# A change to a kernel

A Trainium2 kernel in raw Bass. Each change is traced through the code before it is run; then its result is given, and at the end why.

## The inputs

From the reference program:

~~~python
kernel_name = 'mk_seq_postln_d1_jaxref_r4_4f130a'
~~~

The reference program's inputs, by name, type and shape:

~~~text
L0_attn_x: float32 [4, 512, 1024]
L0_attn_wq: float32 [1024, 1024]
L0_attn_wk: float32 [1024, 256]
L0_attn_wv: float32 [1024, 256]
L0_attn_wo: float32 [1024, 1024]
L0_ffn_gate_t: int32 [3584, 1024]
L0_ffn_up_t: int32 [3584, 1024]
L0_ffn_down_t: int32 [1024, 3584]
L0_ffn_gate_s: float32 [3584]
L0_ffn_up_s: float32 [3584]
L0_ffn_down_s: float32 [1024]
~~~

## The kernel

This version passes the check below. Parts that the changes do not touch are left out, as marked.

~~~python
import collections
import itertools
from contextlib import ExitStack
import numpy as np
import concourse.bass as bass
from concourse import mybir
from concourse.alu_op_type import AluOpType as ALU
F32, F16, BF16, I32 = mybir.dt.float32, mybir.dt.float16, mybir.dt.bfloat16, mybir.dt.int32
ACT = mybir.ActivationFunctionType
P = 128
B, S, D = 4, 512, 1024
NH, NKV, HD = 32, 8, 32
REP = NH // NKV
FF = 3584
KD = D // P
NT = S // P
TILES = B * NT
HALF = 512
UH = 8
UNITS = NH // UH
NU = B * UNITS
UG = UH // REP
FC = FF // P
# ... lines 24 to 38 left out
ROW_HEADS = (4, 2, 1, 1)
ROW_USES = [(i, h) for i in range(NT) for h in range(0, UH, ROW_HEADS[i])]
OUT_SLOTS = (4, 5, 7, 8, 9, 11, 12, 13, 14, 14, 15, 15)
NROW = len(ROW_USES)
KEY_HEADS = (1, 1, 2, 4)
KEY_USES = [(G, j, h) for G in range(UG) for j in reversed(range(NT)) for h in range(0, REP, KEY_HEADS[j])]
NKEY = len(KEY_USES)
# ... lines 46 to 52 stand in the diff
NNAT = 2
FIRST = (("x", 0, 0), ("wq", 0, 0), ("wq", 0, 1), ("wkv", 0, 0), ("wkv", 0, 1), ("wkv", 0, 2), ("wkv", 0, 3), ("x", 0, 1), ("x", 0, 2), ("x", 0, 3), ("wq", 1, 0), ("wq", 1, 1))
NFIRST = len(FIRST)
PE, SC, VE, PO, SY = "PE", "ACT", "DVE", "POOL", "SP"
PASSES = 2
PT = TILES // PASSES
PAIRS = PT // 2
NF = FC // 2
ROUNDS = PASSES * NF
USES = 2 * ROUNDS
ND = 6
PLAIN = 2 * (ND - 1)
DOWN_ROUNDS = [list(range(p * NF + 2 * d, p * NF + (2 * d + 2 if d < ND - 1 else NF))) for p in range(PASSES) for d in range(ND)]
DOWN_OF = {r: q for q, rounds in enumerate(DOWN_ROUNDS) for r in rounds}
A_FORMS = {"A11": 0, "A12": 1, "S3": 2, "A22": 3, "S1": 4, "S2": 5, "S4": 6}
B_FORMS = {"B11": 0, "B21": 1, "T1": 2, "T2": 3, "B22": 4, "T3": 5, "T4": 6}
PRODUCTS = [("P", False, "A11", "B11"), ("Y", False, "A12", "B21"), ("Z", False, "S1", "T1"), ("P", True, "S2", "T2"),
            ("Z", True, "S4", "B22"), ("P", True, "S3", "T3"), ("P", True, "A22", "T4")]
NPR = len(PRODUCTS)
def bank_set(use):
    return use % 2 if use > 3 else 0
PRODUCT_ORDER = [(use, i) for use in range(USES) for i in range(NPR)]
for use in range(4, USES - 1):
    if use != 2 * NF - 1:
        at = PRODUCT_ORDER.index((use, NPR - 1))
        PRODUCT_ORDER[at:at + 2] = reversed(PRODUCT_ORDER[at:at + 2])
PRODUCT_N = {which: n + 1 for n, which in enumerate(PRODUCT_ORDER)}
BLOCKS = [(0, 0), (0, 1), (1, 1), (1, 0)]
DOWN_PRODUCTS = [(False, "A11", "B11", (0, 0)), (False, "S1", "T1", (1, 1)), (True, "S2", "T2", (0, 1)), (True, "S4", "B22", (0, 1)),
                 (True, "S3", "T3", (1, 1)), (False, "A12", "B21", (0, 0)), (True, "A22", "T4", (1, 0))]
DOWN_B = {"B11": 0, "T3": 1, "B21": 2, "B22": 3, "T1": 4, "T2": 5, "T4": 6}
DOWN_MADE = ["T1", "T3", "T2", "T4"]
# ... lines 85 to 99 stand in the diff
    return 2 * pair + odd, half
def down_before(q, m):
    earlier = [w for w in DOWNS[:DOWN_N[q, m]] if w[0] // ND == q // ND and down_block(*w) == down_block(q, m)]
    return earlier[-1] if earlier else None
DOWN_BEFORE = {which: down_before(*which) for which in DOWNS}
DOWN_LAST = {q: (q, m) for q, m in DOWNS}
def done_with(q, i):
# ... lines 107 to 113 stand in the diff
class Waits:
    def __init__(self, engine):
        self.engine, self.passed = engine, {}
    def wait_ge(self, sem, n):
        if n > self.passed.get(id(sem), 0):
            self.passed[id(sem)] = n
            self.engine.wait_ge(sem, n)
class Plan:
    def __init__(self):
        self.pieces, self.order, self.norms = {}, {e: [] for e in (PE, SC, VE, PO, SY)}, []
    def put(self, engine, rank, us, *name, after=(), takes=None, frees=None, lands=HOP, moves=0.0):
        assert name not in self.pieces, name
        self.pieces[name] = (engine, rank, us, after, takes, frees, lands, moves)
    def close(self):
        left, then = {}, collections.defaultdict(list)
# ... lines 129 to 133 left out
        may = {name: 0.0 for name in self.pieces}
# ... lines 135 to 141 left out
        for _ in self.pieces:
# ... lines 143 to 158 left out
            _, _, us, _, takes, frees, lands, moves = self.pieces[name]
# ... lines 160 to 177 left out
    def nth(self, engine, *kinds):
        chosen = [(k, w) for k, w in self.order[engine] if k in kinds]
        return {(k, *w): i + 1 for i, (k, w) in enumerate(chosen)}
def attention_plan(plan):
    put = plan.put
# ... lines 183 to 195 left out
    for n, (what, b, j) in enumerate(loads):
        at = ranks[what, b, j]
        before = n - 2 if n >= NFIRST + 2 else NFIRST - 1 if what == "wo" else -1
# ... lines 199 to 212 left out
        at = len(items) // 2
# ... lines 214 to 225 left out
    for n, (at, long, (what, w, t)) in enumerate(groups):
# ... lines 227 to 247 left out
        one = ("k" if what == "kv" else "q", w, t)
# ... lines 249 to 257 left out
        old = w - QS if one[0] == "q" else UNITS * (w - 1) - 1
        put(SY, end + 4, .4, "stack", *one, moves=TURN_MOVES, after=[("nat_lo", *one)] + (
            [("score_k", old, *KEY_USES[-1])] if old >= 0 else []))
    for u in range(NU):
        b, _ = units(u)
        at = SLOT * (u - 1) - 10.0
        for n, (i, h) in enumerate(ROW_USES):
            before = [("row_max", u, *ROW_USES[n - 2])] if n > 1 else [("row_max", u - 1, *ROW_USES[n - 2])] if u else []
            cols = ROW_HEADS[i] * (i + 2) * P
# ... lines 267 to 278 left out
    for m, (u, G, j, h) in enumerate(keys):
        b, _ = units(u)
        q = u * UG + G
        last, old = divmod(q - 1, UG), divmod(q - 2, UG)
        at = SLOT * (u + (m % NKEY) / NKEY)
        cols = KEY_HEADS[j] * (S - j * P)
        one = (u, G, j, h)
# ... lines 286 to 308 left out
    put = plan.put
# ... lines 310 to 319 left out
    for form in MADE[2:] if odd else MADE[:2]:
        n = MADE.index(form)
        at = end + 7 + 2 * n
        before = (pair, MADE[n - 1]) if n else (pair - 1, MADE[-1])
# ... lines 324 to 328 left out
                "T1": [("norm", tile), ("x1_lo", pair, "B21")], "T3": [("x1_form", pair, "T1"), ("x1_store", tile)],
# ... lines 330 to 336 left out
    put = plan.put
# ... lines 338 to 343 left out
def ffn_plan(plan):
    put = plan.put
    one = 8 * .216
    start = SLOT * NU + 6.0
    outputs = [("proj", "out", TILES - 1, 1, KD - 1)]
    over = outputs + [("xF_store", p, MADE[-1]) for p in range(TILES // 2)] + [("x1_store", t) for t in range(TILES)]
    scores = [("score_k", NU - 1, *KEY_USES[-1])]
    attention = [("pv", NU - 1, UG - 1, 0), ("sums", NU - 1, UG - 1)]
    clock, use_at, down_at = start, {}, {}
    left = list(DOWNS)
    for n in range(ROUNDS):
# ... lines 355 to 364 stand in the diff
    def ended(use, i):
        return ("product", use // 2, use % 2, i)
    for use in range(USES):
        n, w = divmod(use, 2)
        at = use_at[use]
# ... lines 370 to 376 stand in the diff
            if i == 0 and old is not None:
                after.append(("hidden" if old % 2 else "silu", old // 2, 3))
            elif i == 1 and old is not None:
                after.append(("copy", *divmod(old, 2), 0))
            elif i == 2 and old is not None:
                after.append(("sum", *divmod(old, 2), 1))
# ... lines 383 to 385 left out
        old = [[], [], []]
# ... lines 387 to 411 left out
        at = {form: use_at[use] + (2.8, 7.4, 8.4, 10)[k] * one + .8 for k, form in enumerate(HID_PLAIN)}
        at.update(S3=at["A21"] + 1.5, S1=at["A22"] + 1.5, S2=at["A22"] + 3, S4=at["A12"] + 1.5)
        forms, old = hid_forms(n), room_after(n)
        room = [("down", *DOWN_LAST[old])] if old is not None else []
        room += ([("acc", *DOWN_LAST[old])] if n >= NF else []) + (outputs if n > 1 else [])
        for f, form in enumerate(forms):
            k = HID_PLAIN.index(form) if form in HID_PLAIN else None
            before = [("hid_lo", n, forms[f - 1])] if f else []
            if form in HID_MADE:
                made = {"S3": [("hidden", n, 1)], "S1": [("hidden", n, 2), ("hid_form", n, "S3")], "S2": [("hid_form", n, "S1")],
                        "S4": [("hid_form", n, "S2"), ("hidden", n, 3), ("hid_lo", n, "S3")]}[form]
                put(PO, at[form] - 1.4, 1.35, "hid_form", n, form, after=made)
            put(SC, at[form], .65, "hid_hi", n, form, after=[("hidden", n, k) if k is not None else ("hid_form", n, form)] + room + (
                [("hid_hi", n, forms[f - 1])] if f else []))
            put(VE, at[form] + .7, .75, "hid_lo", n, form, after=[("hid_hi", n, form)] + before)
    for d, (q, m) in enumerate(DOWNS):
        at = down_at[q, m]
# ... lines 429 to 453 stand in the diff
            normed(plan, TILES + tile, [("acc", q, m)], at + one + 1)
# ... lines 455 to 486 stand in the diff
        put(SY, at, .4, "xF_load", p, form, pair, moves=TURN_MOVES, after=[
            ("xF_store", p * PAIRS + pair, form), ("proj", "q", NU - 1, NT - 1, KD - 1)] + (
            [ended(2 * NF - 1, i)] if p else []) + ([("xF_load", *FORM_LOADS[m - FLIGHT])] if m >= FLIGHT else []))
def block_kernel(nc, xT, x, wq, wkv, wo, gateT, upT, downT, gate_s, up_s, down_s,
# ... lines 491 to 496 stand in the diff
    plan.put(PO, SLOT, 3.0, "bound", 0, 0, after=[("bound", 0)])
    plan.put(VE, SLOT, .8, "bound", 1, after=[("bound", 0, 0)])
    attention_plan(plan)
# ... lines 500 to 502 left out
    with ctx:
        def sem(name):
            return ctx.enter_context(nc.semaphore(name))
        def sb(where, name, shape, dt):
            return where.enter_context(nc.sbuf_tensor(name, [P, *shape], dt))
        bank = [ctx.enter_context(nc.psum_tensor(f"bank{i}", [P, HALF], F32)) for i in range(8)]
# ... lines 509 to 550 left out
        BB = ctx.enter_context(ExitStack())
        xF = sb(BB, "x1_forms", [PAIRS, NPR, KD * P], F16)
        gate_t = sb(BB, "gate_blocks", [4, HALF], F32)
        w_form = sb(BB, "weight_forms", [4, NPR, HALF], F16)
        w_page = [sb(BB, f"w_page{i}", [D], F32) for i in range(3)]
        up_t = sb(BB, "up_blocks", [3, HALF], F32)
        ring = [sb(BB, f"down_forms{i}", [3 * NPR * HALF], F16) for i in range(3)]
        hid_f = [r[:, 0:2 * NPR * HALF].rearrange("p (f a c) -> p f a c", f=NPR, a=2) for r in ring]
# ... lines 559 to 567 stand in the diff
        s_const, s_scale, s_set = sem("const_dma"), sem("scale_dma"), sem("const_set")
        s_first = [sem(f"first_page_dma{i}") for i in range(NFIRST)]
        s_page = [sem(f"page_dma{i}") for i in range(2)]
        s_hi, s_lo = sem("split_hi"), sem("split_lo")
        s_proj, s_proj_taken, s_v = sem("projected"), sem("projection_taken"), sem("v_copied")
        s_rot, s_add, s_nhi, s_nlo = sem("rotated"), sem("rope_added"), sem("nat_hi"), sem("nat_lo")
        s_stack = [sem(f"stack_dma{i}") for i in range(NNAT)]
        s_sq, s_max, s_part, s_mtr, s_mcopy = (
            sem("score_q"), sem("row_max"), sem("max_part"), sem("max_tr"), sem("max_copied"))
        s_mrow = [sem(f"max_row_dma{n}") for n in range(MROWS)]
        s_sk, s_exp, s_caus, s_pv = sem("score_k"), sem("exp"), sem("causal"), sem("pv")
        s_pre, s_sums = sem("presum"), sem("sums")
        s_scale_att, s_ahi, s_alo = sem("att_scaled"), sem("att_hi"), sem("att_lo")
        s_att = [sem(f"att_store_dma{i}") for i in range(2)]
        s_att_in = sem("att_load_dma")
        s_row = [sem(f"row_load_dma{i}") for i in range(2)]
        s_res, s_stat, s_newton, s_norm = sem("residual"), sem("norm_stat"), sem("newton"), sem("normed")
        s_x1 = [sem(f"x1_store_dma{i}") for i in range(2)]
        s_x1hi, s_x1lo = sem("x1_hi"), sem("x1_lo")
        s_x1f, s_xF = sem("x1_form"), sem("x1_form_store_dma")
        s_xF_in = [[sem(f"x1_form{i}_load_dma{pair}") for pair in range(PAIRS)] for i in range(NPR)]
        s_wpage = [sem(f"w_page_dma{i}") for i in range(3)]
# ... lines 590 to 595 stand in the diff
        s_last, s_half, s_out = sem("last_added"), sem("half_stats"), sem("out_dma")
        proj = [w for k, w in plan.order[PE] if k == "proj" and w[3] == KD - 1]
        proj_n = {w[:3]: n for n, w in enumerate(proj)}
        taken = plan.nth(VE, "rotate", "residual")
        row_n = {w: n for n, (k, w) in enumerate([p for p in plan.order[PE] if p[0] == "score_q"])}
        rot_n = {w: n for n, (k, w) in enumerate([p for p in plan.order[VE] if p[0] == "rotate"])}
        for engine, kind in ((PO, "rope_add"), (SC, "nat_hi"), (VE, "nat_lo"), (SY, "stack")):
# ... lines 603 to 605 left out
        for engine, kind in ((SC, "split_hi"), (VE, "split_lo")):
# ... lines 607 to 610 left out
        cast_n = plan.nth(SC, "w_cast")
# ... lines 612 to 615 left out
        for engine, kind in ((VE, "x1_lo"), (SY, "xF_store")):
# ... lines 617 to 623 left out
        def x1_form_of(pair, form):
            even, odd = row_of(2 * pair), row_of(2 * pair + 1)
            left, right = slice(0, HALF), slice(HALF, D)
# ... lines 627 to 644 left out
        def source_of(what, b, j):
            if what == "wkv":
                return wkv[j]
            if what == "wo":
                return wo[:, j:j + 1, :]
            return (xT if what == "x" else wq)[b, j]
# ... lines 651 to 663 stand in the diff
            old = room_after(n)
            if old is not None:
                on.wait_ge(s_down, DOWN_N[DOWN_LAST[old]] + 1)
            on.wait_ge(s_last, 2 * PT * (n // NF))
# ... lines 668 to 706 left out
        def tensor_program(e):
# ... lines 708 to 717 left out
            for kind, which in plan.order[PE]:
                if kind == "proj":
                    what, w, part, k = which
# ... lines 721 to 727 left out
                    if what == "out":
# ... lines 729 to 731 left out
                        dst, cols = bank[n % 2][:, :], slice(part * HALF, (part + 1) * HALF)
                        left, right = att, wo_p
                        rows = slice(0, P)
                    elif what == "q":
# ... lines 736 to 738 left out
                        dst, cols = bank[n % 2][:, 0:UH * HD], slice(g * UH * HD, (g + 1) * UH * HD)
                        left, right = xT_p, wq_p
                    else:
                        on.wait_ge(s_lo, split_n["x", w, part] + 1)
                        on.wait_ge(s_lo, split_n["wkv", 0, k // 2] + 1)
                        dst, cols = bank[n % 2][:, :], slice(0, 2 * NKV * HD)
                        left, right = xT_p, wkv_p
# ... lines 746 to 751 left out
                elif kind == "score_q":
                    u, i, h0 = which
                    b, m, n = u // UNITS, row_n[which], (i + 1) * P
                    to = bank[3 + m % 2][:, 0:ROW_HEADS[i] * n].rearrange("p (h c) -> p h c", c=n)
# ... lines 756 to 773 left out
                elif kind == "score_k":
                    u, G, j, h0 = which
                    b, lo, m, n = u // UNITS, j * P, key_n(*which), S - j * P
                    to = bank[5 + m % 2][:, 0:KEY_HEADS[j] * n].rearrange("p (h c) -> p h c", c=n)
# ... lines 778 to 808 left out
                            t = nc.tensor.matmul(bank[TRANS][h * HD:(h + 1) * HD, j * P:S], ones[:, :], p32[j][:, h, :],
                                                 start=j == 0, stop=j == 1, tile_position=(0, h * HD))
                    t.then_inc(s_sums, 1)
                elif kind == "product":
# ... lines 813 to 821 stand in the diff
                    on.wait_ge(s_max, NU * NROW)
                    old = use_before(use)
                    if use == 5:
                        on.wait_ge(s_proj_taken, len(taken))
                        on.wait_ge(s_mcopy, NU)
                        on.wait_ge(s_scale_att, 4 * NU * UG)
                    elif i == 0 and use:
                        on.wait_ge(s_hid if old % 2 else s_silu, 4 * (old // 2 + 1))
                    elif i == 1 and use:
                        on.wait_ge(s_copy, 3 * old + 1)
                    elif i == 2 and use:
                        on.wait_ge(s_blk, 3 * old + 2)
# ... lines 834 to 841 left out
                    for k, a in itertools.product(range(KD // 2), range(2)):
                        col = (a * (KD // 2) + k) * P
                        t = nc.tensor.matmul(strassen[bank_set(use)][to][:, :], w_form[:, use % 4, A_FORMS[a_form], k * P:(k + 1) * P],
                                             xF[:, :, B_FORMS[b_form], col:col + P], start=not added and k == a == 0,
                                             stop=k == KD // 2 - 1 and a == 1, skip_group_check=True)
                    t.then_inc(s_prod, 1)
                elif kind == "down":
                    q, m = which
                    n, rounds = DOWN_N[which], DOWN_ROUNDS[q]
# ... lines 851 to 866 stand in the diff
                        added, a_form, b_form, _ = DOWN_PRODUCTS[i]
                        for r in rounds:
                            on.wait_ge(s_hlo, lo_n(r, a_form))
# ... lines 870 to 876 stand in the diff
                                                     stop=r == rounds[-1] and a == 1, skip_group_check=True)
                    t.then_inc(s_down, 1)
        def scalar_program(e):
            on = Waits(e)
# ... lines 881 to 886 left out
            for kind, which in plan.order[SC]:
# ... lines 888 to 938 left out
                elif kind == "norm":
                    n = ln_n[which[0]]
                    slot, tile = n % 2, which[0] % TILES
                    to = row_of(tile)[:, :] if which[0] < TILES else acc[:, tile % PT, :]
                    on.wait_ge(s_newton, 14 * (n + 1))
                    nc.scalar.activation(to, to, ACT.Identity, bias=rstd[:, slot, 2:3], scale=rstd[:, slot, 1:2]).then_inc(s_norm, 1)
                elif kind == "w_cast":
                    n, (w, r, c) = w_n[which], which
                    on.wait_ge(s_wpage[n % 3], 16 * (n // 3 + 1))
                    if w < 2:
                        use = 2 * r + w
# ... lines 950 to 960 stand in the diff
                    use = 2 * n + w
                    to = (up_t if w else gate_t)[:, (0, 2, 1)[i], :]
                    on.wait_ge(s_prod, PRODUCT_N[use, (1, 2, 3)[i]])
                    attention_over(on)
                    if n and plain(n - 1):
# ... lines 966 to 975 left out
                    nc.scalar.activation(to, strassen[bank_set(use)][("Y", "Z", "P")[i]][:, :], ACT.Copy).then_inc(s_copy, 1)
                elif kind == "silu":
# ... lines 978 to 982 left out
                    else:
                        on.wait_ge(s_prod, PRODUCT_N[2 * n, NPR - 1])
                        on.wait_ge(s_hlo, HID_BASE[n])
                    src = gate_t[:, k, :] if k < 3 else strassen[bank_set(2 * n)]["P"][:, :]
                    nc.scalar.activation(gate_t[:, k, :], src, ACT.Silu,
                                         scale=sg[:, 2 * (n % NF) + r:2 * (n % NF) + r + 1]).then_inc(s_silu, 1)
                elif kind == "hid_hi":
                    n, form = which
                    to, made = hid_of(n, form)
# ... lines 992 to 999 left out
        def vector_program(e):
# ... lines 1001 to 1005 left out
            for kind, which in plan.order[VE]:
# ... lines 1007 to 1014 left out
                elif kind == "rotate":
                    what, w, t = which
# ... lines 1017 to 1088 left out
                elif kind == "residual":
                    tile, h = which
                    n = proj_n["out", tile, h]
                    cols = slice(h * HALF, (h + 1) * HALF)
# ... lines 1093 to 1099 left out
                elif kind == "norm_stats":
# ... lines 1101 to 1106 left out
                    nc.vector.tensor_scalar(v, mv[:, slot, 1:2], EPS, None, ALU.add).then_inc(s_stat, 1)
                    on.wait_ge(s_stat, 3 * n + 2)
                    nc.vector.tensor_scalar(r.bitcast(I32), v.bitcast(I32), -0.5, float(0x5F3759DF),
                                            ALU.mult, ALU.add).then_inc(s_stat, 1)
                elif kind == "x1_lo":
                    before_form(on, *which)
                    on.wait_ge(s_x1hi, made_n[which] + 1)
                    nc.vector.scalar_tensor_tensor(x1_p[:, 1, :], x1_form_of(*which), X1_UP, x1_p[:, 0, :],
                                                   ALU.mult, ALU.subtract).then_inc(s_x1lo, 1)
# ... lines 1116 to 1131 left out
                elif kind == "w_form":
                    use, k = which
                    form = [w_form[:, use % 4, i, :] for i in range(NPR)]
                    for c in range(2):
                        on.wait_ge(s_cast, cast_n["w_cast", use % 2, use // 2, c])
                    on.wait_ge(s_wform, 4 * use + k)
# ... lines 1138 to 1143 stand in the diff
                    block = (up_t if w else gate_t)[:, k, :]
                    on.wait_ge(s_copy, 3 * use + (1, 3, 3)[k])
                    on.wait_ge(s_prod, PRODUCT_N[use, (0, 4, 5)[k]])
                    nc.vector.tensor_tensor(block, strassen[bank_set(use)]["Z" if k == 1 else "P"][:, :], block, ALU.add).then_inc(s_blk, 1)
                elif kind == "hidden":
# ... lines 1149 to 1153 left out
                    else:
                        on.wait_ge(s_prod, PRODUCT_N[2 * n + 1, NPR - 1])
# ... lines 1156 to 1158 left out
                elif kind == "hid_lo":
                    n, form = which
                    to, made = hid_of(n, form)
                    on.wait_ge(s_hhi, lo_n(n, form))
                    nc.vector.tensor_tensor(to[:, 1, :], made, to[:, 0, :], ALU.subtract).then_inc(s_hlo, 1)
# ... lines 1164 to 1166 left out
                elif kind == "acc":
                    q, m = which
                    n, (p, part), (i, h) = DOWN_N[which], divmod(q, ND), down_block(q, m)
                    cols, old = slice(h * HALF, (h + 1) * HALF), DOWN_BEFORE[which]
                    got, dst = down_bank[n % 2], acc[:, i, cols]
                    on.wait_ge(s_down, n + 1)
# ... lines 1173 to 1196 left out
        def gpsimd_program(e):
# ... lines 1198 to 1201 left out
            for kind, which in plan.order[PO]:
                if kind == "rope_add":
                    r = rot_n[which]
                    what, w, t = which
                    on.wait_ge(s_proj_taken, taken["rotate", what, w, t])
                    to = ropeA[:, r % NNAT, :]
# ... lines 1208 to 1215 left out
                elif kind == "presum":
# ... lines 1217 to 1220 left out
                    to = p32[j][:, :, P:S - j * P]
# ... lines 1222 to 1243 left out
                elif kind == "scale_row":
# ... lines 1245 to 1247 left out
                    on.wait_ge(s_acc, DOWN_N[done_with(p * ND + ND - 2, i)] + 1)
                    nc.gpsimd.tensor_tensor(acc[:, i, :], acc[:, i, :], ds, ALU.mult).then_inc(s_scaled, 1)
                elif kind == "hid_form":
                    n, form = which
                    _, to = hid_of(n, form)
                    k = hform_n["hid_form", n, form]
                    on.wait_ge(s_hid, 4 * n + {"S3": 2, "S1": 3, "S2": 3, "S4": 4}[form])
                    if form == "S3":
                        nc.gpsimd.tensor_tensor(to, gate_t[:, 0, :], gate_t[:, 1, :], ALU.subtract).then_inc(s_hform, 1)
                    elif form == "S1":
                        nc.gpsimd.tensor_tensor(to, gate_t[:, 1, :], gate_t[:, 2, :], ALU.add).then_inc(s_hform, 1)
                    elif form == "S2":
                        on.wait_ge(s_hform, k - 1)
                        nc.gpsimd.tensor_tensor(to, up_t[:, 1, :], gate_t[:, 0, :], ALU.subtract).then_inc(s_hform, 1)
                    else:
# ... lines 1263 to 1277 stand in the diff
                    left, right = slice(0, HALF), slice(HALF, D)
                    to = x1_form_of(pair, form)
                    on.wait_ge(s_norm, norm_n["norm", 2 * pair + 1])
                    on.wait_ge(s_x1f, form_n["x1_form", pair, form] - 1)
                    if form == "T1":
                        on.wait_ge(s_x1lo, made_n[pair, "B22"])
                        nc.gpsimd.tensor_tensor(to, odd[:, left], even[:, left], ALU.subtract).then_inc(s_x1f, 1)
                    elif form == "T3":
                        on.wait_ge(s_x1[1], 16 * (pair + 1))
                        nc.gpsimd.tensor_tensor(to, odd[:, right], odd[:, left], ALU.subtract).then_inc(s_x1f, 1)
                    elif form == "T2":
                        on.wait_ge(s_x1lo, made_n[pair, "T1"] + 1)
                        nc.gpsimd.tensor_tensor(to, odd[:, left], even[:, left], ALU.add).then_inc(s_x1f, 1)
                    else:
                        on.wait_ge(s_x1lo, made_n[pair, "T3"] + 1)
                        nc.gpsimd.tensor_tensor(to, even[:, right], t1[:, :], ALU.subtract).then_inc(s_x1f, 1)
        def sync_program(e):
            on = Waits(e)
            for kind, which in plan.order[SY]:
# ... lines 1297 to 1303 left out
                elif kind == "stack":
                    what, w, t = which
# ... lines 1306 to 1336 left out
                elif kind == "row_load":
# ... lines 1338 to 1341 left out
                    else:
                        on.wait_ge(s_x1[tile % 2], 16 * (tile // 2))
                        on.wait_ge(s_x1f, 4 * (tile // 2))
                        if tile % 2:
                            on.wait_ge(s_x1lo, NPR * (tile // 2))
# ... lines 1347 to 1355 left out
                elif kind == "xF_load":
                    p, form, pair = which
                    i = B_FORMS[form]
                    on.wait_ge(s_xF, 16 * (made_n[p * PAIRS + pair, form] + 1))
                    on.wait_ge(s_proj, PROJ_LAST_Q)
                    if p:
                        on.wait_ge(s_prod, PRODUCT_N[2 * NF - 1, i])
# ... lines 1363 to 1366 left out
                    e.dma_start_transpose(xF[:, pair, i, :].rearrange("p (c t) -> p c t", c=KD),
                                          xF_dram[p * PAIRS + pair, i]).then_inc(s_xF_in[i][pair], 16)
                elif kind == "w_load":
                    n, (w, r, c) = w_n[which], which
                    on.wait_ge(s_cast, n - 2)
# ... lines 1372 to 1387 stand in the diff
                    on.wait_ge(s_norm, norm_n["norm", TILES + tile])
                    e.dma_start(out[tile], acc[:, tile % PT, :]).then_inc(s_out, 16)
            on.wait_ge(s_out, 16 * TILES)
        with nc.Block() as block:
# ... lines 1392 to 1444 left out
~~~

## The check

Each version is built for the chip and then run in the instruction-level simulator with its race detector on. The run must end, and the outputs must be finite and agree with the reference within bounds. A version can fail by a data race, a semaphore race, a deadlock, NaN or inf, wrong values, a read of memory that it has not written, or a refusal by the build. The simulator fills memory that was never written with NaN and refuses most reads of bytes that still belong to an earlier tile.

## Change 1, to the kernel above

~~~diff
--- before.py
+++ after.py
@@ -46,7 +46,7 @@
 SLOT = 46.0
 HOP = .15
 LANDS = 1.9
-PAGE_MOVES, FORM_MOVES, TURN_MOVES = 1.85, .95, 1.31
+PAGE_MOVES, FORM_MOVES, TURN_MOVES, FORMS_MOVE = 1.85, .95, 1.31, 3.3
 HELD = 1e9
 PROJ_US = {"q": 2.62, "kv": 5.2, "out": 5.2}
 QS = 3
@@ -85,15 +85,15 @@
 HID_FORMS = ["A11", "S3", "A22", "S1", "S2", "A12", "S4"]
 HID_MADE = ["S3", "S1", "S2", "S4"]
 HID_PLAIN = ["A11", "A21", "A22", "A12"]
-DOWNS = [(q, m) for q in range(PASSES * ND) for m in range(PAIRS * NPR if q % ND < ND - 1 else 2 * PT)]
+DOWNS = [(q, m) for q in range(PASSES * ND) for m in range(PAIRS * NPR if ND <= q < PASSES * ND - 1 else 2 * PT)]
 DOWN_N = {which: n for n, which in enumerate(DOWNS)}
 def plain(n):
-    return n % NF >= PLAIN
+    return n < NF or n % NF >= PLAIN
 def hid_forms(n):
     return HID_PLAIN if plain(n) else HID_FORMS
 HID_BASE = [sum(len(hid_forms(r)) for r in range(n)) for n in range(ROUNDS + 1)]
 def down_block(q, m):
-    if q % ND == ND - 1:
+    if plain(DOWN_ROUNDS[q][0]):
         return divmod(m, 2)
     pair, i = divmod(m, NPR)
     odd, half = DOWN_PRODUCTS[i][3]
@@ -107,7 +107,9 @@
     return [w for w in DOWNS if w[0] == q and down_block(*w)[0] == i][-1]
 def room_after(n):
     p, r = divmod(n, NF)
-    return DOWN_OF[p * NF + min(r - 3, PLAIN - 1)] if r > 2 else p * ND - 1 if p else None
+    if p == 0:
+        return DOWN_OF[r - 4] if r > 3 else None
+    return DOWN_OF[p * NF + min(r - 3, PLAIN - 1)] if r > 2 else p * ND - 1
 MADE = ["B11", "B21", "B22", "T1", "T3", "T2", "T4"]
 FORM_LOADS = [(p, product[3], pair) for p in range(PASSES) for product in PRODUCTS for pair in range(PAIRS)]
 FLIGHT = 3
@@ -355,10 +357,10 @@
         for w in range(2):
             use_at[2 * n + w] = clock
             clock += NPR * one
-            for _ in range(10):
+            for _ in range(4 if n < NF else 10):
                 if left and DOWN_ROUNDS[left[0][0]][-1] < n:
                     down_at[left.pop(0)] = clock
-                    clock += one / 2
+                    clock += one if n < NF else one / 2
         while n % NF == NF - 1 and left and DOWN_ROUNDS[left[0][0]][-1] <= n:
             down_at[left.pop(0)] = clock
             clock += 2 * one
@@ -370,7 +372,10 @@
         for i, (_, _, _, form) in enumerate(PRODUCTS):
             at = use_at[use] + (i + (0, 0, 1, 2, 2, 2, 3)[i]) * one
             after = [("xF_load", n // NF, form, pair) for pair in range(PAIRS)]
-            after += [("w_cast", w, n, 0)] if i < 2 else [("w_form", use, (0, 0, 0, 1, 2, 3, 3)[i])]
+            if n < NF:
+                after += [("w_cast", w, n, 0)] if i < 2 else [("w_form", use, (0, 0, 0, 1, 2, 3, 3)[i])]
+            else:
+                after += [("w_in", use)]
             n_back = PRODUCT_N[use, i] - 2
             after += [ended(*PRODUCT_ORDER[n_back])] if n_back >= 0 else [("exp", NU - 1, *KEY_USES[-1]), ("row_max", NU - 1, *ROW_USES[-1])]
             old = use_before(use)
@@ -429,25 +434,26 @@
         p, part = divmod(q, ND)
         i, h = down_block(q, m)
         tile, rounds = p * PT + i, DOWN_ROUNDS[q]
-        if part < ND - 1:
+        if not plain(rounds[0]):
             _, a_form, b_form, _ = DOWN_PRODUCTS[m % NPR]
             after = [("hid_lo", r, a_form) for r in rounds]
-            after += [("d_form", r, b_form) if b_form in DOWN_MADE else ("w_cast", 2, r, int(b_form[1]) - 1) for r in rounds]
+            after += [("d_form", r, b_form) if b_form in DOWN_MADE else ("d_in", r) for r in rounds]
         else:
-            after = [("hid_lo", rounds[-1], HID_PLAIN[-1])] + [("w_cast", 2, r, c) for r in rounds for c in range(2)]
-        put(PE, at + 5, one * len(rounds) / (4 if part < ND - 1 else 2), "down", q, m, after=after + (
+            after = [("hid_lo", rounds[-1], HID_PLAIN[-1])]
+            after += [("w_cast", 2, r, c) for r in rounds for c in range(2)] if p == 0 else [("d_in", r) for r in rounds]
+        put(PE, at + 5, one * len(rounds) / (2 if plain(rounds[0]) else 4), "down", q, m, after=after + (
             [("down", *DOWNS[d - 1])] if d else [("att_scale", NU - 1, UG - 1)]) + ([("acc", *DOWNS[d - 2])] if d > 1 else []))
         room = [("acc", *DOWNS[d - 1])] if d else []
         if DOWN_BEFORE[q, m] is None:
             room += outputs if i == 0 else over
             room += [("out_store", tile - PT)] if p else []
         if part < ND - 1:
-            put(VE, at + one / 2, .72, "acc", q, m, after=[("down", q, m)] + room)
+            put(VE, at + one / (1 if plain(rounds[0]) else 2), .72, "acc", q, m, after=[("down", q, m)] + room)
         else:
             put(VE, at + one, 2.2, "acc", q, m, after=[("down", q, m), ("ds_scale", p), ("add_x1", tile)] + room + stats_free(plan, len(plan.norms)))
         if part == ND - 2 and (q, m) == done_with(q, i):
             put(PO, at + one + 1, 2.4, "scale_row", tile, after=[("acc", q, m), ("ds_scale", p)])
-            put(SY, at + one, .4, "last_x1", tile, moves=PAGE_MOVES, after=over + [("down", *DOWN_LAST[q - 1])] + (
+            put(SY, at + one, .4, "last_x1", tile, moves=PAGE_MOVES, after=over + ([("down", *DOWN_LAST[q - 1])] if p else []) + (
                 [("add_x1", tile - 1)] if tile else []))
             put(VE, at + one + 5, 1.25, "add_x1", tile, after=[("scale_row", tile), ("last_x1", tile)])
         if h and part == ND - 1:
@@ -455,32 +461,39 @@
             put(SY, at + one + 8, .4, "out_store", tile, moves=PAGE_MOVES, after=[("norm", TILES + tile)])
     for p in range(PASSES):
         at = down_at[p * ND + ND - 2, 0]
-        put(SY, at, .4, "ds_load", p, moves=PAGE_MOVES, after=over + [("down", *DOWN_LAST[p * ND + ND - 3])])
+        put(SY, at, .4, "ds_load", p, moves=PAGE_MOVES, after=over + ([("down", *DOWN_LAST[p * ND + ND - 3]), ("acc", *DOWN_LAST[p * ND - 1])] if p else []))
         put(VE, at + 4, 1.3, "ds_scale", p, after=[("ds_load", p), ("bound", 1)])
     pages = [(w, 0, c) for w in range(2) for c in range(2)]
-    for n in range(ROUNDS):
+    for n in range(NF):
         for w in range(2):
-            pages += [(w, n + 1, c) for c in range(2) if n + 1 < ROUNDS]
-            if w == int(n % 2 == 1 or n % NF == 0):
-                pages += [(2, n, c) for c in range(2)]
+            pages += [(w, n + 1, c) for c in range(2) if n + 1 < NF] + [(2, n, w)]
     for i, (w, r, c) in enumerate(pages):
         use = 2 * r + w
-        at = (use_at[use] - 12 if w < 2 else use_at[2 * r + 1] - 6 + c) if r else start
+        at = (use_at[use] - 12 if w < 2 else use_at[2 * r + 1] - 12 + c) if r else start
         put(SY, at - 6, .4, "w_load", w, r, c, moves=PAGE_MOVES, after=scores + ([("w_cast", *pages[i - 3])] if i > 2 else []))
-        room = [ended(use - 4, NPR - 1)] if w < 2 and use > 3 else []
+        room = []
+        if w < 2 and use > 3:
+            room = [ended(use - 4, NPR - 1), ("w_store", use - 4)]
         if w == 2:
-            old = room_after(r)
-            room = outputs + ([("down", *DOWN_LAST[old])] if old is not None else []) + (
-                [("acc", *DOWN_LAST[old])] if old is not None and r >= NF else [])
+            room = outputs + ([("down", *DOWN_LAST[DOWN_OF[r - 4]]), ("d_store", r - 4)] if r > 3 else [])
         put(SC, at, 1.06, "w_cast", w, r, c, after=[("w_load", w, r, c)] + room + ([("w_cast", *pages[i - 1])] if i else []))
         if w < 2 and c == 1:
             for k in range(4):
                 put(VE, at + 1 + .5 * k, .45, "w_form", use, k,
                     after=[("w_cast", w, r, 0), ("w_cast", w, r, 1)] + ([("w_form", use, k - 1)] if k else [("w_form", use - 1, 3)] if use else []))
-        if w == 2 and c == 1 and not plain(r):
+            put(SY, at + 6, .4, "w_store", use, moves=FORMS_MOVE, after=[("w_form", use, 3)])
+        if w == 2 and c == 1:
+            put(SY, at + 6, .4, "d_store", r, moves=PAGE_MOVES, after=[("w_cast", w, r, 0), ("w_cast", w, r, 1)])
+    for n in range(NF, ROUNDS):
+        for use in range(2 * n, 2 * n + 2):
+            put(SY, use_at[use] - 20, .4, "w_in", use, moves=FORMS_MOVE, after=[ended(use - 4, NPR - 1), ("w_store", use - 2 * NF)] + (
+                [("w_store", use - 4)] if use - 4 < 2 * NF else []))
+        at, old = use_at[2 * n + 1] - 6, room_after(n)
+        put(SY, at, .4, "d_in", n, moves=PAGE_MOVES, after=[("d_store", n - NF), ("down", *DOWN_LAST[old])] + (
+            [("acc", *DOWN_LAST[old])] if old == ND - 1 else []))
+        if not plain(n):
             for k, form in enumerate(DOWN_MADE):
-                put(PO, at + 1 + 1.35 * k, 1.35, "d_form", r, form, after=[("w_cast", w, r, 0), ("w_cast", w, r, 1)] + (
-                    [("d_form", r, DOWN_MADE[k - 1])] if k else []))
+                put(VE, at + 6 + .5 * k, .45, "d_form", n, form, after=[("d_in", n)] + ([("d_form", n, DOWN_MADE[k - 1])] if k else []))
     for m, (p, form, pair) in enumerate(FORM_LOADS):
         i = [product[3] for product in PRODUCTS].index(form)
         at = SLOT * (NU - 1) + 1.4 * m if p == 0 else use_at[2 * NF - 1] + (i + 1) * one
@@ -491,6 +504,8 @@
                  rope, causal, identH, identB, out):
     x1_dram = nc.dram_tensor("x1_spill", [TILES, P, D], F32, kind="Internal").ap()
     att_dram = nc.dram_tensor("att_spill", [B, NT, P, 2, KD, P], F16, kind="Internal").ap()
+    wF_dram = nc.dram_tensor("weight_forms_spill", [2 * NF, P, NPR * HALF], F16, kind="Internal").ap()
+    wd_dram = nc.dram_tensor("w_down_spill", [NF, P, 2 * D], F16, kind="Internal").ap()
     xF_dram = nc.dram_tensor("x1_forms_spill", [TILES // 2, NPR, P, 2 * HALF], F16, kind="Internal").ap()
     plan = Plan()
     plan.put(VE, SLOT, .4, "bound", 0, after=[("proj", "q", 1, NT - 1, KD - 1)])
@@ -559,9 +574,9 @@
         wd_f = [r[:, 2 * NPR * HALF:3 * NPR * HALF].rearrange("p (f c) -> p f c", f=NPR) for r in ring]
         hid_end, wd_end = 8 * HALF, 12 * HALF
         hid_p = [ring[i][:, at:at + hid_end].rearrange("p (f a c) -> p f a c", f=4, a=2)
-                 for i, at in ((1, 0), (2, 0), (0, 0), (0, wd_end))]
+                 for i, at in ((0, 0), (1, 0), (2, 0), (0, wd_end))]
         wd_p = [ring[i][:, at:at + 2 * D].rearrange("p (c d) -> p c d", c=2)
-                for i, at in ((1, hid_end), (2, hid_end), (0, hid_end), (2, wd_end + 2 * D))]
+                for i, at in ((0, hid_end), (1, hid_end), (2, hid_end), (2, wd_end + 2 * D))]
         ds, x1_row = (ring[1][:, wd_end + 2 * D * i:wd_end + 2 * D * (i + 1)].bitcast(F32) for i in range(2))
         last = ring[2][:, wd_end:wd_end + 2 * D].bitcast(F32)
         acc = sb(BB, "acc", [PT, D], F32)
@@ -590,6 +605,8 @@
         s_cast, s_wform = sem("w_cast"), sem("w_form")
         s_prod, s_copy, s_blk, s_silu, s_hid = sem("product"), sem("copied"), sem("block_sum"), sem("silu"), sem("hidden")
         s_hform, s_dform = sem("hid_form"), sem("down_form")
+        s_wst, s_win = ([sem(f"weight_forms_{what}_dma{i}") for i in range(4)] for what in ("store", "load"))
+        s_dst, s_din = [sem(f"w_down_store_dma{i}") for i in range(4)], [sem(f"w_down_load_dma{i}") for i in range(4)]
         s_hhi, s_hlo, s_down, s_acc = sem("hid_hi"), sem("hid_lo"), sem("down"), sem("acc")
         s_bound, s_ds, s_ds_in, s_xrow, s_scaled, s_added = (
             sem("bound"), sem("ds_scaled"), sem("ds_dma"), sem("x1_row_dma"), sem("row_scaled"), sem("x1_added"))
@@ -651,13 +668,17 @@
         def as_parts(what, page):
             return page.rearrange("p (k c) -> p k c", k={"x": KD, "wkv": 2, "wq": 4, "wo": 1}[what])
         hform_n = plan.nth(PO, "hid_form")
-        dform_n = plan.nth(PO, "d_form")
+        dform_n = plan.nth(VE, "d_form")
         def lo_n(n, form):
             return HID_BASE[n] + hid_forms(n).index(form) + 1
+        def place_of(n):
+            return n % 4 if n < NF else (1, 2, 0, 3)[n % NF - PLAIN]
+        def din_n(n):
+            return (n - NF) // 4 + 1
         def hid_of(n, form):
             if plain(n):
                 k = HID_PLAIN.index(form)
-                return hid_p[n % NF - PLAIN][:, k], gate_t[:, k, :]
+                return hid_p[place_of(n)][:, k], gate_t[:, k, :]
             made = {"S3": up_t[:, 0, :], "S1": up_t[:, 1, :], "S2": up_t[:, 2, :], "S4": up_t[:, 0, :]}
             return hid_f[n % NF % 3][:, HID_FORMS.index(form)], made[form] if form in made else gate_t[:, HID_PLAIN.index(form), :]
         def place_free(on, n):
@@ -813,9 +834,12 @@
                     n, w, i = which
                     use = 2 * n + w
                     to, added, a_form, b_form = PRODUCTS[i]
-                    if i < 2:
+                    if n >= NF:
+                        on.wait_ge(s_win[use % 4], 16 * ((use - 2 * NF) // 4 + 1))
+                    elif i < 2:
                         on.wait_ge(s_cast, cast_n["w_cast", w, n, 0])
-                    on.wait_ge(s_wform, 4 * use + (0, 0, 1, 2, 3, 4, 4)[i])
+                    else:
+                        on.wait_ge(s_wform, 4 * use + (0, 0, 1, 2, 3, 4, 4)[i])
                     for pair in range(PAIRS):
                         on.wait_ge(s_xF_in[B_FORMS[b_form]][pair], 16 * (n // NF + 1))
                     on.wait_ge(s_exp, NU * NKEY)
@@ -851,16 +875,19 @@
                     to = down_bank[n % 2]
                     on.wait_ge(s_acc, n - 1)
                     on.wait_ge(s_scale_att, 4 * NU * UG)
-                    if q % ND == ND - 1:
+                    if plain(rounds[0]):
                         i, h = divmod(m, 2)
                         cols = slice(h * HALF, (h + 1) * HALF)
                         on.wait_ge(s_hlo, HID_BASE[rounds[-1] + 1])
                         for r, c in itertools.product(rounds, range(2)):
-                            on.wait_ge(s_cast, cast_n["w_cast", 2, r, c])
+                            if r < NF:
+                                on.wait_ge(s_cast, cast_n["w_cast", 2, r, c])
+                            else:
+                                on.wait_ge(s_din[(r - NF) % 4], 16 * din_n(r))
                             k = BLOCKS.index((c, i % 2))
                             for a in range(2):
-                                t = nc.tensor.matmul(to[:, :], hid_p[r % NF - PLAIN][:, k, a, i // 2 * P:(i // 2 + 1) * P],
-                                                     wd_p[r % NF - PLAIN][:, c, cols], start=r == rounds[0] and c == a == 0,
+                                t = nc.tensor.matmul(to[:, :], hid_p[place_of(r)][:, k, a, i // 2 * P:(i // 2 + 1) * P],
+                                                     wd_p[place_of(r)][:, c, cols], start=r == rounds[0] and c == a == 0,
                                                      stop=r == rounds[-1] and c == a == 1)
                     else:
                         pair, i = divmod(m, NPR)
@@ -870,7 +897,7 @@
                             if b_form in DOWN_MADE:
                                 on.wait_ge(s_dform, dform_n["d_form", r, b_form])
                             else:
-                                on.wait_ge(s_cast, cast_n["w_cast", 2, r, int(b_form[1]) - 1])
+                                on.wait_ge(s_din[(r - NF) % 4], 16 * din_n(r))
                             for a in range(2):
                                 t = nc.tensor.matmul(to[:, :], hid_f[r % NF % 3][:, HID_FORMS.index(a_form), a, pair * P:(pair + 1) * P],
                                                      wd_f[r % NF % 3][:, DOWN_B[b_form], :], start=not added and r == rounds[0] and a == 0,
@@ -950,11 +977,13 @@
                         scores_over(on)
                         if use > 3:
                             on.wait_ge(s_prod, PRODUCT_N[use - 4, NPR - 1])
+                            on.wait_ge(s_wst[use % 4], 16 * (use // 4))
                         to = w_form[:, use % 4, 2 * c:2 * c + 2, :].rearrange("p a b -> p (a b)")
                     else:
                         projections_over(on)
                         place_free(on, r)
-                        to = wd_p[r % NF - PLAIN][:, c, :] if plain(r) else wd_f[r % NF % 3][:, 2 * c:2 * c + 2, :].rearrange("p a b -> p (a b)")
+                        on.wait_ge(s_dst[r % 4], 16 * (r // 4))
+                        to = wd_p[place_of(r)][:, c, :]
                     nc.scalar.activation(to, w_page[n % 3][:, :].bitcast(I32), ACT.Copy).then_inc(s_cast, 1)
                 elif kind == "copy":
                     n, w, i = which
@@ -1138,6 +1167,14 @@
                     to, left, right, op = ((4, 2, 3, ALU.add), (5, 4, 0, ALU.subtract), (6, 1, 5, ALU.subtract),
                                            (2, 0, 2, ALU.subtract))[k]
                     nc.vector.tensor_tensor(form[to], form[left], form[right], op).then_inc(s_wform, 1)
+                elif kind == "d_form":
+                    n, form = which
+                    b = wd_f[n % NF % 3]
+                    on.wait_ge(s_din[(n - NF) % 4], 16 * din_n(n))
+                    on.wait_ge(s_dform, dform_n["d_form", n, form] - 1)
+                    to, left, right, op = {"T1": (4, 1, 0, ALU.subtract), "T3": (1, 3, 1, ALU.subtract),
+                                           "T2": (5, 1, 0, ALU.add), "T4": (6, 2, 5, ALU.subtract)}[form]
+                    nc.vector.tensor_tensor(b[:, to, :], b[:, left, :], b[:, right, :], op).then_inc(s_dform, 1)
                 elif kind == "sum":
                     n, w, k = which
                     use = 2 * n + w
@@ -1263,15 +1300,6 @@
                         on.wait_ge(s_hform, k - 1)
                         on.wait_ge(s_hlo, lo_n(n, "S3"))
                         nc.gpsimd.tensor_tensor(to, gate_t[:, 3, :], up_t[:, 2, :], ALU.subtract).then_inc(s_hform, 1)
-                elif kind == "d_form":
-                    n, form = which
-                    b = wd_f[n % NF % 3]
-                    for c in range(2):
-                        on.wait_ge(s_cast, cast_n["w_cast", 2, n, c])
-                    on.wait_ge(s_dform, dform_n["d_form", n, form] - 1)
-                    to, left, right, op = {"T1": (4, 1, 0, ALU.subtract), "T3": (1, 3, 1, ALU.subtract),
-                                           "T2": (5, 1, 0, ALU.add), "T4": (6, 2, 5, ALU.subtract)}[form]
-                    nc.gpsimd.tensor_tensor(b[:, to, :], b[:, left, :], b[:, right, :], op).then_inc(s_dform, 1)
                 elif kind == "x1_form":
                     pair, form = which
                     even, odd = row_of(2 * pair), row_of(2 * pair + 1)
@@ -1372,16 +1400,41 @@
                     scores_over(on)
                     ch = 2 * r % FC + c
                     e.dma_start(w_page[n % 3][:, :].bitcast(I32), (gateT, upT, downT)[w][ch]).then_inc(s_wpage[n % 3], 16)
+                elif kind == "w_store":
+                    use = which[0]
+                    on.wait_ge(s_wform, 4 * use + 4)
+                    e.dma_start(wF_dram[use], w_form[:, use % 4, :, :].rearrange("p f c -> p (f c)")).then_inc(s_wst[use % 4], 16)
+                elif kind == "d_store":
+                    n = which[0]
+                    for c in range(2):
+                        on.wait_ge(s_cast, cast_n["w_cast", 2, n, c])
+                    e.dma_start(wd_dram[n], wd_p[place_of(n)].rearrange("p c d -> p (c d)")).then_inc(s_dst[n % 4], 16)
+                elif kind == "w_in":
+                    use = which[0]
+                    on.wait_ge(s_prod, PRODUCT_N[use - 4, NPR - 1])
+                    for i in range(4):
+                        on.wait_ge(s_wst[i], 16 * len(range(i, min(2 * NF, use - 2 * NF + 1), 4)))
+                    on.wait_ge(s_wst[use % 4], 16 * len(range(use % 4, 2 * NF, 4)))
+                    e.dma_start(w_form[:, use % 4, :, :].rearrange("p f c -> p (f c)"), wF_dram[use - 2 * NF]).then_inc(s_win[use % 4], 16)
+                elif kind == "d_in":
+                    n = which[0]
+                    place_free(on, n)
+                    for i in range(4):
+                        on.wait_ge(s_dst[i], 16 * len(range(i, NF, 4)))
+                    to = wd_p[place_of(n)].rearrange("p c d -> p (c d)") if plain(n) else wd_f[n % NF % 3][:, 0:4, :].rearrange("p f c -> p (f c)")
+                    e.dma_start(to, wd_dram[n - NF]).then_inc(s_din[(n - NF) % 4], 16)
                 elif kind == "ds_load":
                     outputs_over(on)
-                    on.wait_ge(s_down, DOWN_N[DOWN_LAST[which[0] * ND + ND - 3]] + 1)
+                    if which[0]:
+                        on.wait_ge(s_down, DOWN_N[DOWN_LAST[which[0] * ND + ND - 3]] + 1)
                     e.dma_start(ds, down_s.partition_broadcast(P)).then_inc(s_ds_in, 16)
                 elif kind == "last_x1":
                     tile = which[0]
                     on.wait_ge(s_x1[tile % 2], 16 * (tile // 2 + 1))
                     on.wait_ge(s_added, tile)
                     outputs_over(on)
-                    on.wait_ge(s_down, DOWN_N[DOWN_LAST[tile // PT * ND + ND - 3]] + 1)
+                    if tile >= PT:
+                        on.wait_ge(s_down, DOWN_N[DOWN_LAST[tile // PT * ND + ND - 3]] + 1)
                     e.dma_start(x1_row, x1_dram[tile]).then_inc(s_xrow, 16)
                 elif kind == "out_store":
                     tile = which[0]
~~~

### Trace

Step 1, the hunks in order.
- Constants: adds `FORMS_MOVE`.
- `DOWNS`, `plain`, `down_block`: pass 0 becomes plain, with 16 downs per part.
- `room_after`: pass 0 looks four rounds back.
- Down pacing: 4 per use at a full `one` in pass 0.
- Product plan: pass 1 depends on `w_in`.
- Down, acc and `last_x1` plan: plain tests; pass 0 loses its down dependency.
- Page plan: pages only for `n < NF`; adds `w_store`, `d_store`, `w_in`, `d_in`; `d_form` moves from POOL to VE.
- DRAM: `wF_dram` and `wd_dram` added.
- `hid_p`, `wd_p`: new ring places.
- Semaphores: `s_wst`, `s_win`, `s_dst`, `s_din`, four each.
- `dform_n` on VE; adds `place_of`, `din_n`.
- Product and down waits: `s_win`, `s_din`, `place_of`.
- `w_cast`: waits on `s_wst`, `s_dst`.
- VE gains `d_form`; POOL loses it.
- SY gains four DMA kinds; `ds_load` and `last_x1` skip a wait in pass 0.

Step 2, ring geometry. A ring holds 3*7*512 = 10752 elements. `hid_p` occupies ring 0, 1 and 2 at 0..4096 and ring 0 at 6144..10240. `wd_p` occupies 4096..6144 of each ring, and ring 2 at 8192..10240. `ds` and `x1_row` fill ring 1 at 6144..10240; `last` is ring 2 at 6144..8192. All are disjoint, so four pass-0 rounds can be resident beside the scale row.

Step 3, can pass 0 reuse a place too early? Round 4 takes place 0, last used by round 0. `DOWN_OF[r - 4]` gives q 0, covering rounds 0 and 1. Round 10 (place 2, old 6) gives q 3; round 13 (place 1, old 9) gives q 4. `place_free` waits for `DOWN_LAST[old]` plus one. That closes the PE reads. The spill reads of the same bytes are closed by `on.wait_ge(s_dst[r % 4], 16 * (r // 4))`: 16 for round 4, 48 for round 12.

Step 4, does that make a cycle? Parts q 0 to q 4 each have 16 downs; eight are placed per round, so q 0 runs in rounds 2 and 3, q 4 in 10 and 11, and q 5 at the end of round 13. Round 4 needs q 0; round 13 needs q 4. Page order is `(0,n+1,0),(0,n+1,1),(2,n,0),(1,n+1,0),(1,n+1,1),(2,n,1)`; of the down parts, the cast of (2,4,0) needs only q 0, which `down_at` places in rounds 2 and 3, ahead of round 4. Both c values appear, since `w` supplies c. No cycle.

Step 5, down arithmetic in pass 0. `divmod(m, 2)` gives tile 0..7 and half. `BLOCKS.index((c, i % 2))` matches `HID_PLAIN`: A11, A21, A22, A12. Pair is `i // 2`; the matmul is 128 by 512 into one bank, with `start` on the first round. The bank is guarded by `on.wait_ge(s_acc, n - 1)`. Most of the body of `acc` is left out; its printed lines take row and half from `down_block` and the earlier down from `DOWN_BEFORE`, both recomputed.

Step 6, weight-form spill. `w_store` waits `4 * use + 4`, so all seven forms exist, including the overwritten form 2. Cast of use 4 waits `s_wst[0]` at 16; use 27 waits `s_wst[3]` at 96, the six earlier stores of that slot. Stores on one semaphore are serialized by that wait. The PE no longer waits `s_wform` for i < 2, but A11 and A12 come from cast c = 0, which it does wait on.

Step 7, `w_in`. Use 28: product (24,6), partial waits of 16 on slot 0 and zero elsewhere, then `s_wst[0]` at 16*7 = 112. Since 28 % 4 = 0, the row loaded belongs to the same slot, so this proves both the DRAM write and the last store's read. Use 31 needs store 27; use 55 finds everything complete. The swapped product order still leaves (use,6) the last reader of its use. `s_win` reaches 16 for 28..31 and 112 for 52..55, and each reload follows products that waited for the previous one. The Trainium skill's DMA page says only the full 16 shows that all data has landed, and warns of two in-flight DMAs sharing one semaphore; neither occurs here.

Step 8, `d_in`. Rounds 14 to 16 wait for q 5 and `s_last` at 16; round 17 for q 6; round 24 for q 9; rounds 25 to 27 for q 10. Rounds 24, 25, 26, 27 go to places 1, 2, 0, 3. Ring 1's last Strassen round is 21 (q 9), ring 2's is 22 and ring 0's is 23 (q 10), so each is free. The code waits for all `s_dst`, whereas the plan names only `d_store` n-14. Could round 14 sit ahead of `d_store` 13 on SY? It depends on the last down of q 5, which depends on both casts of round 13; `d_store` 13 is ready by then and has the lower rank (about `use_at[27] - 5` against `use_at[29] - 6`). Part of the planner's selection is left out, but those figures put the store first.

Step 9, `s_din` sharing: n and n+4 share one. Round 18 waits for q 6, which includes round 14; 27 shares with 23 and waits for q 10. They never fly together.

Step 10, does pass-1 hidden data overwrite a spill still being read? `hid_f` covers 0..7168, so forms 4 and 5 (S2, A12) cover 4096..6144, the source of `d_store` 12 in ring 0. `place_free` does not wait for `s_dst`, and cast 12 only proves three stores of slot 0. One remaining chain is `d_in` 14 (all `s_dst`), then VE `d_form` 14, then VE `hidden`, then `hid_hi`. `d_form` is planned near `use_at[29]`; S2 and A12 are planned some 17 µs later, after `hidden` work on the same VE queue. This edge comes from plan order instead of an explicit wait, but the numbers hold it by a wide margin. Rounds 15 and 16 inherit it.

Step 11, VE `d_form`. fp16 SBUF operands on all partitions are legal for VE. Slots 0..3 hold B11, B12, B21, B22 from the contiguous load. T1 uses B12-B11, T3 overwrites slot 1, T2 adds B11 to that, T4 subtracts it from B21. Each step waits on the previous increment, and `s_din` guards the first.

Step 12, early scale loads. Pass-0 `ds_load` and `last_x1` now rest on `outputs_over`, whose body is left out; the plan's `over` includes the outputs, the x1 stores and the form stores. In pass 0 nothing else uses ring 1 above 6144. `s_added` guards `x1_row`. In pass 1 the q 9 wait remains, and rewriting by rounds 15 onward follows `s_last` at 16, after the pass-0 accs that use `ds`.

Step 13, first-use overlay. `hid_hi` waits for the outputs only for n > 1. Rounds 0 and 1 still write below 7168 of rings 0 and 1, as before; casts call `projections_over`. The new ring-0 place above 6144 is round 3, which waits.

Step 14, resources. SBUF does not grow. Sixteen more semaphores leave the printed ones around 130 of the 256 on the core, of which some are reserved.

Step 15, weighing. No certain fault appears. The riskiest new access is `hid_hi` over the source of `d_store`, ordered through `d_in`'s loop over `s_dst` and `d_form`'s `on.wait_ge(s_din[(n - NF) % 4], 16 * din_n(n))`. A data race there is the main residual doubt, followed by the unseen `acc` lines. The forecast is a pass.

Verdict before the run: it passes the check (chance of passing: 80 in 100).

### Result

The version passed the check. It also gave the right result on a Trainium2 chip.

## Why change 1 passed

A near version failed with a semaphore race:

~~~text
SemaphoreRace: DVE (I-18196) waits for semaphore $211 w_down_load_dma0 >= 16, which can be met by SP (I-22559) (incremented it to 16) and also by SP (I-22561) (incremented it to 32): on hardware the wait may pass after either.
~~~

From that version to this one:

~~~diff
--- before.py
+++ after.py
@@ -607,5 +607,5 @@
         s_hform, s_dform = sem("hid_form"), sem("down_form")
         s_wst, s_win = ([sem(f"weight_forms_{what}_dma{i}") for i in range(4)] for what in ("store", "load"))
-        s_dst, s_din = [sem(f"w_down_store_dma{i}") for i in range(4)], [sem(f"w_down_load_dma{i}") for i in range(2)]
+        s_dst, s_din = [sem(f"w_down_store_dma{i}") for i in range(4)], [sem(f"w_down_load_dma{i}") for i in range(4)]
         s_hhi, s_hlo, s_down, s_acc = sem("hid_hi"), sem("hid_lo"), sem("down"), sem("acc")
         s_bound, s_ds, s_ds_in, s_xrow, s_scaled, s_added = (
@@ -675,5 +675,5 @@
             return n % 4 if n < NF else (1, 2, 0, 3)[n % NF - PLAIN]
         def din_n(n):
-            return (n - NF) // 2 + 1
+            return (n - NF) // 4 + 1
         def hid_of(n, form):
             if plain(n):
@@ -884,5 +884,5 @@
                                 on.wait_ge(s_cast, cast_n["w_cast", 2, r, c])
                             else:
-                                on.wait_ge(s_din[r % 2], 16 * din_n(r))
+                                on.wait_ge(s_din[(r - NF) % 4], 16 * din_n(r))
                             k = BLOCKS.index((c, i % 2))
                             for a in range(2):
@@ -898,5 +898,5 @@
                                 on.wait_ge(s_dform, dform_n["d_form", r, b_form])
                             else:
-                                on.wait_ge(s_din[r % 2], 16 * din_n(r))
+                                on.wait_ge(s_din[(r - NF) % 4], 16 * din_n(r))
                             for a in range(2):
                                 t = nc.tensor.matmul(to[:, :], hid_f[r % NF % 3][:, HID_FORMS.index(a_form), a, pair * P:(pair + 1) * P],
@@ -1171,5 +1171,5 @@
                     n, form = which
                     b = wd_f[n % NF % 3]
-                    on.wait_ge(s_din[n % 2], 16 * din_n(n))
+                    on.wait_ge(s_din[(n - NF) % 4], 16 * din_n(n))
                     on.wait_ge(s_dform, dform_n["d_form", n, form] - 1)
                     to, left, right, op = {"T1": (4, 1, 0, ALU.subtract), "T3": (1, 3, 1, ALU.subtract),
@@ -1423,5 +1423,5 @@
                         on.wait_ge(s_dst[i], 16 * len(range(i, NF, 4)))
                     to = wd_p[place_of(n)].rearrange("p c d -> p (c d)") if plain(n) else wd_f[n % NF % 3][:, 0:4, :].rearrange("p f c -> p (f c)")
-                    e.dma_start(to, wd_dram[n - NF]).then_inc(s_din[n % 2], 16)
+                    e.dma_start(to, wd_dram[n - NF]).then_inc(s_din[(n - NF) % 4], 16)
                 elif kind == "ds_load":
                     outputs_over(on)
~~~

The place most easily broken is the reuse of a `d_in` completion semaphore. Rounds 14, 15 and 16 all get q 5 from `room_after`, so their three loads can be in flight together.

The near version indexed `s_din[n % 2]`, which put rounds 14 and 16 on `w_down_load_dma0`. The DVE wait for 16 could then be met by I-22559 or by I-22561, two places later on SP. These are the loads of rounds 14 and 16: they are the semaphore's first two increments, and its next load, round 18, must wait for q 6. Per the DMA skill page, the engines of one DMA finish independently, so two DMAs sharing a semaphore can satisfy a wait before the first has landed. `d_form` could then subtract blocks that had not arrived.

Here `s_din[(n - NF) % 4]` with `din_n` as `(n - NF) // 4 + 1` gives rounds 14 to 17 a semaphore each. The next sharer of round 14 is round 18. Its `d_in` calls `place_free`, which waits `DOWN_N[DOWN_LAST[old]] + 1` with old = q 6, the part over rounds 14 and 15. Those downs need `d_form` of round 14, so the earlier waits on that semaphore have passed before the second increment is issued.

The deciding rule comes from the message and the DMA page.

The trace in hindsight. The forecast was right. Step 9 decided it: 18 follows q 6, and 27 shares with 23 and follows q 10. Both recount correctly.

Step 10's plan-order edge from `d_form` to `hidden` and `hid_hi`, which protects the source of `d_store` 12, had no explicit wait behind it; the race detector accepted this build's order. With the base at `use_at[29]` for round 14, the printed offsets put the `hid_hi` of S2 and A12 about 18 µs later, so its 17 µs is slightly low and the margin stands. Step 8 leaned on the partly omitted planner, step 12 on the body of `outputs_over`, and step 5 on most of `acc`; the pass settles these for the checker, and the chip run also gave the right result.

To carry over. When DMA loads are prefetched through a few rotating semaphores, list which loads the slot-free waits allow in flight at once, the first rounds included, and check that no two of them share a semaphore on which a wait counts one and not the other.
